# A change to a kernel

A Trainium2 kernel in Tile for eight cores. Each change is traced through the code before it is run; then its result is given, and at the end why.

## The inputs

From the reference program:

~~~python
kernel_name = 'mk_seq_postln_d1_jaxref_r4_01a5a1'
~~~

The reference program's inputs, by name, type and shape, before any split over the cores:

~~~text
L0_attn_x: bfloat16 [8, 512, 256]
L0_attn_Wkqv: bfloat16 [4, 256, 768]
L0_attn_Wm1: bfloat16 [4, 256, 512]
L0_attn_bm1: bfloat16 [4, 512]
L0_attn_Wm2: bfloat16 [4, 256, 256]
L0_attn_bm2: bfloat16 [4, 256]
L0_attn_gn_g: bfloat16 [4, 256]
L0_attn_gn_b: bfloat16 [4, 256]
L0_attn_Wf1: bfloat16 [4, 256, 512]
L0_attn_bf1: bfloat16 [4, 512]
L0_attn_Wf2: bfloat16 [4, 512, 256]
L0_attn_bf2: bfloat16 [4, 256]
L0_attn_ln_g: bfloat16 [4, 256]
L0_attn_ln_b: bfloat16 [4, 256]
L0_ffn_Wr: bfloat16 [256, 8]
L0_ffn_br: bfloat16 [8]
L0_ffn_W1: bfloat16 [8, 256, 1024]
L0_ffn_b1: bfloat16 [8, 1024]
L0_ffn_W2: bfloat16 [8, 1024, 256]
L0_ffn_b2: bfloat16 [8, 256]
~~~

## The kernel

This version passes the check below.

~~~python
import numpy as np
import concourse.bass as bass
from concourse import mybir
BF = mybir.dt.bfloat16
F32 = mybir.dt.float32
HF = mybir.dt.float16
I32 = mybir.dt.int32
ALU = mybir.AluOpType
ACTF = mybir.ActivationFunctionType
AX = mybir.AxisListType
L, T, D = 4, 512, 256
E, F = 8, 1024
H = 256
QM, QA, QB, QK = 1597263007.0, -3.2380736180447443, 4.713306446460327, 6.127038652446029
QC = QK ** -0.5
def input_shard_spec():
    return {"L0_attn_x": (("core_a", "core_b", "hbm"), None, None)}
def kernel(tc, ins, outs):
    nc = tc.nc
    out = outs[0]
    PE, ACT, DVE, POOL, SP = nc.tensor, nc.scalar, nc.vector, nc.gpsimd, nc.sync
    x_in = ins["L0_attn_x"]
    W1, W2, Wr = ins["L0_ffn_W1"], ins["L0_ffn_W2"], ins["L0_ffn_Wr"]
    rn_np = np.ascontiguousarray((1.0 + np.sqrt(np.arange(T, dtype=np.float32))).astype(np.float32).reshape(4, 128).T)
    rn_dram = nc.inline_tensor(rn_np, name="rn_tab")
    kt_np = np.zeros((1, 3, 2, 8), dtype=np.float32)
    kt_np[0, 0] = 1.0 / np.arange(1, 9, dtype=np.float32)
    kt_np[0, 1] = -kt_np[0, 0]
    kt_np[0, 2] = 1.0
    kt_np[0, 2, :, 0] = 0.0
    k_dram = nc.inline_tensor(kt_np.reshape(1, 48), name="k_tab")
    with (
        tc.sbuf_pool(name="const", bufs=1) as const,
        tc.sbuf_pool(name="wts", bufs=1) as wts,
        tc.sbuf_pool(name="act", bufs=2) as act,
        tc.sbuf_pool(name="small", bufs=4) as small,
        tc.psum_pool(name="ps", bufs=1) as psp,
    ):
        def psA(shape, dtype=F32):
            return psp.tile(shape, dtype, tag="pa", name="pa", bufs=4)
        def psB(shape, dtype=F32):
            return psp.tile(shape, dtype, tag="pb", name="pb", bufs=4)
        def rsqrt(vk, n):
            z, w, t, r = (small.tile([128, n], F32, name=f"rq{i}_{n}") for i in range(4))
            DVE.tensor_scalar(z[:].bitcast(I32), vk.bitcast(I32), -0.5, QM, op0=ALU.mult, op1=ALU.add)
            if n == 1:
                DVE.scalar_tensor_tensor(w[:], in0=z[:], scalar=z[:, 0:1], in1=vk, op0=ALU.mult, op1=ALU.mult)
            else:
                DVE.tensor_mul(w[:], z[:], z[:])
                DVE.tensor_mul(w[:], w[:], vk)
            DVE.scalar_tensor_tensor(t[:], in0=w[:], scalar=QA, in1=w[:], op0=ALU.add, op1=ALU.mult)
            i = DVE.scalar_tensor_tensor(r[:], in0=t[:], scalar=QB, in1=z[:], op0=ALU.add, op1=ALU.mult)
            return r, i
        def order(later, earlier):
            tc.add_manual_dep(later.ins, earlier.ins.name, mybir.DependencyInfo(mybir.DependencyClass.NoSync, mybir.DependencyReason.DATA), reason="order")
        pe_order = tc.manual_schedule(engines={mybir.EngineType.PE})
        identf = const.tile([128, 128], F32, name="identf")
        POOL.memset(identf[:], 1.0)
        POOL.affine_select(out=identf[:], in_=identf[:], compare_op=ALU.is_equal, fill=0.0, base=0, pattern=[[-1, 128]], channel_multiplier=1)
        ident = const.tile([128, 128], BF, name="ident")
        DVE.tensor_copy(ident[:], identf[:])
        identh = const.tile([128, 128], HF, name="identh")
        DVE.tensor_copy(identh[:], identf[:])
        mask3 = const.tile([128, 384], F32, name="mask3")
        POOL.memset(mask3[:], 1.0)
        for b in (0, 256):
            POOL.affine_select(out=mask3[:, b:b + 128], in_=mask3[:, b:b + 128], compare_op=ALU.is_ge, fill=0.0, base=0, pattern=[[1, 128]], channel_multiplier=-1)
        epsc = const.tile([128, 2], F32, name="epsc")
        DVE.memset(epsc[:, 0:1], 0.0)
        DVE.memset(epsc[:, 1:2], 1e-5)
        ones = const.tile([128, 1], HF, name="ones")
        DVE.memset(ones[:], 1.0)
        onesp = const.tile([128, 128], F32, name="onesp")
        DVE.memset(onesp[:], 1.0 / 128.0)
        junk = const.tile([128, 512], BF, name="junk")
        DVE.memset(junk[:], 0.0)
        def warm(n, behind=None):
            p = psA([128, 512])
            for _ in range(n):
                i = PE.matmul(p[:], lhsT=junk[:, 0:128], rhs=junk[:], start=True, stop=True, skip_group_check=True)
                if behind is not None:
                    order(i, behind)
        x0N = const.tile([128, 4, D], BF, name="x0N")
        wsb = {}
        def loadw(name, key, l, cols, kc, eng=SP):
            t = wts.tile([128, kc, cols], BF, name=f"{key}_{l}")
            eng.dma_start(out=t[:], in_=ins["L0_attn_" + name][l].rearrange("(c p) n -> p c n", p=128))
            wsb[key, l] = t
        SP.dma_start(out=x0N[:, 0:2, :], in_=x_in[0, 0:H].rearrange("(c p) d -> p c d", p=128))
        loadw("Wkqv", "kqv", 0, 768, 2)
        SP.dma_start(out=x0N[:, 2:4, :], in_=x_in[0, H:T].rearrange("(c p) d -> p c d", p=128))
        names = [("L0_attn_bm1", 16), ("L0_attn_bm2", 8), ("L0_attn_gn_g", 8), ("L0_attn_gn_b", 8),
                 ("L0_attn_bf1", 16), ("L0_attn_bf2", 8), ("L0_attn_ln_g", 8), ("L0_attn_ln_b", 8)]
        rowsA = const.tile([80, 128], BF, name="rowsA")
        off = {}
        o = 0
        for n, r in names:
            off[n] = o
            o += r
        o = 0
        loadw("Wm1", "m1", 0, 512, 2)
        loadw("Wm2", "m2", 0, 256, 2)
        loadw("Wf1", "f1", 0, 512, 2)
        loadw("Wf2", "f2", 0, 256, 4)
        for i, (n, r) in enumerate(names):
            (POOL if i % 2 else SP).dma_start(out=rowsA[o:o + r, :], in_=ins[n].rearrange("l (c p) -> (l c) p", p=128))
            o += r
        rn = const.tile([128, 4], F32, name="rn")
        POOL.dma_start(out=rn[:], in_=rn_dram[:])
        lgr = const.tile([128, L, D], BF, name="lgr")
        lbr = const.tile([128, L, D], BF, name="lbr")
        POOL.dma_start(out=lgr[:].rearrange("p l d -> p (l d)"), in_=ins["L0_attn_ln_g"].rearrange("(o l) d -> o (l d)", o=1).partition_broadcast(128))
        POOL.dma_start(out=lbr[:].rearrange("p l d -> p (l d)"), in_=ins["L0_attn_ln_b"].rearrange("(o l) d -> o (l d)", o=1).partition_broadcast(128))
        lg3, lb3 = lgr[:, 3, :], lbr[:, 3, :]
        rowsB = const.tile([64, 128], BF, name="rowsB")
        for l in range(1, L):
            loadw("Wkqv", "kqv", l, 768, 2)
            loadw("Wm1", "m1", l, 512, 2)
            loadw("Wm2", "m2", l, 256, 2)
            loadw("Wf1", "f1", l, 512, 2)
            loadw("Wf2", "f2", l, 256, 4)
        ktab = const.tile([128, 3, 2, 8], F32, name="ktab")
        br_bc = const.tile([128, E], BF, name="br_bc")
        wr_sb = const.tile([128, 2, E], BF, name="wr_sb")
        b2_sb = const.tile([E, D], BF, name="b2_sb")
        SP.dma_start(out=rowsB[:], in_=ins["L0_ffn_b1"].rearrange("e (c p) -> (e c) p", p=128))
        SP.dma_start(out=ktab[:].rearrange("p a t k -> p (a t k)"), in_=k_dram[:].partition_broadcast(128))
        SP.dma_start(out=br_bc[:], in_=ins["L0_ffn_br"].rearrange("(o e) -> o e", o=1).partition_broadcast(128))
        SP.dma_start(out=wr_sb[:], in_=Wr.rearrange("(c p) e -> p c e", p=128))
        SP.dma_start(out=b2_sb[:], in_=ins["L0_ffn_b2"][:, :])
        w1_sb, w2_sb = [], []
        for e in range(E):
            t = wts.tile([128, 2, F], BF, name=f"w1_{e}")
            SP.dma_start(out=t[:], in_=W1[e].rearrange("(c p) n -> p c n", p=128))
            w1_sb.append(t)
            t = wts.tile([128, F // 128, D], BF, name=f"w2_{e}")
            SP.dma_start(out=t[:], in_=W2[e].rearrange("(c p) n -> p c n", p=128))
            w2_sb.append(t)
        pe_order.__enter__()
        ACT.preload_act_table(ACTF.Silu)
        warm(4)
        x0T = [const.tile([128, 2, H], HF, name=f"x0T{h}") for h in range(2)]
        for h in range(2):
            p = psA([128, 2, H], BF)
            for c in range(2):
                for t in range(2):
                    PE.transpose(p[:, c, t * 128:(t + 1) * 128], x0N[:, 2 * h + t, c * 128:(c + 1) * 128], ident[:])
            DVE.tensor_copy(x0T[h][:], p[:])
        cols = const.tile([128, 80], F32, name="cols")
        gbf = const.tile([128, 8], F32, name="gbf")
        bf2b = const.tile([128, 8], BF, name="bf2b")
        bm2b = const.tile([128, 8], BF, name="bm2b")
        gnc = const.tile([128, 8], F32, name="gnc")
        def columns():
            pb = psA([128, 128], BF)
            PE.transpose(pb[:, 0:80], rowsA[:], ident[0:80, 0:80])
            DVE.tensor_copy(cols[:], pb[:, 0:80])
            DVE.tensor_add(gbf[:], grp("L0_attn_gn_b"), grp("L0_attn_bf2"))
            DVE.tensor_copy(bf2b[:], grp("L0_attn_bf2"))
            DVE.tensor_copy(bm2b[:], grp("L0_attn_bm2"))
            DVE.tensor_scalar_mul(gnc[:], grp("L0_attn_gn_g"), QC)
        def col(n, l, c, per=2):
            i = off[n] + l * per + c
            return cols[:, i:i + 1]
        def grp(n, cnt=8):
            return cols[:, off[n]:off[n] + cnt]
        x0lb = [const.tile([128, 2, D], HF, name=f"x0lb{h}") for h in range(2)]
        for h in range(2):
            for t in range(2):
                POOL.tensor_add(x0lb[h][:, t, :], x0N[:, 2 * h + t, :], lb3)
        x1N = [const.tile([128, 2, D], HF, name=f"x1N{h}") for h in range(2)]
        def norm_stats(ps, behind=(None, None)):
            s6 = small.tile([128, 2, 6], F32, name="s6")
            m2 = small.tile([128, 2, 2], F32, name="m2")
            for t in range(2):
                i = DVE.bn_stats(s6[:, t, :], ps[t])
                if behind[t] is not None:
                    order(i, behind[t])
                DVE.bn_aggr(m2[:, t, :], s6[:, t, :])
            vk = small.tile([128, 2], F32, name="vk")
            DVE.tensor_scalar(vk[:], m2[:, :, 1], 1e-5, QK, op0=ALU.add, op1=ALU.mult)
            r, i = rsqrt(vk[:], 2)
            return m2, r, i
        x1T = [const.tile([128, 2, H], HF, name=f"x1T{h}") for h in range(2)]
        class Layer:
            def __init__(self, l, xT):
                self.l, self.xT = l, xT
                self.W, self.m1, self.m2, self.f1, self.f2 = (wsb[k, l] for k in ("kqv", "m1", "m2", "f1", "f2"))
                self.kT, self.qT, self.v, self.sd, self.rd, self.rvN, self.rvT, self.u, self.hgb, self.y, self.g, self.nat, self.x = ({} for _ in range(13))
                self.ft = {}
                self.ps = {}
            def fold_turn(self, parts):
                for i, key in parts:
                    p = psA([128, 2, D], BF)
                    for o in range(2):
                        for c in range(2):
                            PE.transpose(p[:, o, c * 128:(c + 1) * 128], self.W[:, c, i * D + o * 128:i * D + (o + 1) * 128], ident[:])
                    t = act.tile([128, 2, D], BF, name=f"fold{key}", bufs=1)
                    ACT.copy(t[:], p[:])
                    self.ft[key] = t
            def fold_qk(self):
                p = psA([128, 2, D])
                for d in range(2):
                    for o in range(2):
                        PE.matmul(p[:, d, :], lhsT=self.ft["q"][:, o, d * 128:(d + 1) * 128], rhs=self.ft["k"][:, o, :],
                                  start=(o == 0), stop=(o == 1), skip_group_check=True)
                self.A = act.tile([128, 2, D], HF, name="foldA", bufs=1)
                ACT.mul(self.A[:], p[:], 1.0 / 16.0)
            def fold_vm(self):
                ps = []
                for d in range(2):
                    p = (psA if d else psB)([128, 2 * D])
                    for o in range(2):
                        PE.matmul(p[:], lhsT=self.ft["v"][:, o, d * 128:(d + 1) * 128], rhs=self.m1[:, o, :], start=(o == 0), stop=(o == 1))
                    ps.append(p)
                self.vm_psum = ps
            def fold_vm_copy(self, after):
                m1 = act.tile([128, 2, 2 * D], HF, name="foldM", bufs=1)
                for d in range(2):
                    order(DVE.tensor_copy(m1[:, d, :], self.vm_psum[d][:]), after)
                self.m1 = m1
            def query(self, h):
                p = psA([128, 2, H])
                for c in range(2):
                    for m in range(2):
                        PE.matmul(p[:, m, :], lhsT=self.A[:, c, m * 128:(m + 1) * 128], rhs=self.xT[h][:, c, :],
                                  start=(c == 0 and m == 0), stop=(c == 1), skip_group_check=True)
                self.qT[h] = act.tile([128, 2, H], HF, name=f"qT{h}", bufs=1)
                (ACT.copy if h else DVE.tensor_copy)(self.qT[h][:], p[:])
            def values(self, h):
                n = act.tile([128, 2, D], HF, name=f"v{h}", bufs=1)
                if h == 0:
                    for t in range(2):
                        POOL.tensor_mul(n[:, t, :], self.nat_in[h][:, t, :], lgr[:, self.l - 1, :])
                        self.v_done = POOL.tensor_add(n[:, t, :], n[:, t, :], lbr[:, self.l - 1, :])
                else:
                    DVE.tensor_mul(n[:], self.nat_in[h][:], lgr[:, self.l - 1:self.l, :].to_broadcast([128, 2, D]))
                    DVE.tensor_add(n[:], n[:], lbr[:, self.l - 1:self.l, :].to_broadcast([128, 2, D]))
                self.v[h] = n
            def kq(self, h):
                for dst, base, nm in ((self.kT, 0, "kT"), (self.qT, 256, "qT")):
                    p = psA([128, 2, H])
                    for m in range(2):
                        for c in range(2):
                            PE.matmul(p[:, m, :], lhsT=self.W[:, c, base + m * 128:base + (m + 1) * 128], rhs=self.xT[h][:, c, :],
                                      start=(c == 0), stop=(c == 1), skip_group_check=True)
                    dst[h] = act.tile([128, 2, H], HF, name=nm + str(h), bufs=1)
                    if base == 0:
                        ACT.copy(dst[h][:], p[:])
                    else:
                        DVE.tensor_scalar_mul(dst[h][:], p[:], 1.0 / 16.0)
            def residual(self, h):
                hg = act.tile([128, 2, H], HF, name=f"hgb{h}", bufs=1)
                for c in range(2):
                    i = POOL.tensor_scalar_add(hg[:, c, :], self.xT[h][:, c, :], gbf[:, self.l * 2 + c:self.l * 2 + c + 1])
                    if self.l:
                        order(i, self.v_done)
                self.hgb[h] = hg
            def diag(self, h):
                p = psA([128, 384])
                for j, (a, b, o0) in enumerate(((0, H, 0), (128, H, H))):
                    for c in range(2):
                        PE.matmul(p[:, o0:o0 + b - a], lhsT=self.kT[h][:, c, j * 128:(j + 1) * 128], rhs=self.qT[h][:, c, a:b],
                                  start=(c == 0), stop=(c == 1), skip_group_check=True)
                s = act.tile([128, 384], HF, name=f"sd{h}", bufs=1)
                i = DVE.tensor_mul(s[:], p[:], mask3[:])
                self.sd[h] = s
            def cross(self):
                p = psA([128, 2, H])
                for j in range(2):
                    for c in range(2):
                        PE.matmul(p[:, j, :], lhsT=self.kT[0][:, c, j * 128:(j + 1) * 128], rhs=self.qT[1][:, c, :],
                                  start=(c == 0), stop=(c == 1), skip_group_check=True)
                self.so = act.tile([128, 2, H], HF, name="so", bufs=1)
                ACT.copy(self.so[:], p[:])
            def vproj(self, h):
                p = psA([128, 2, D])
                for t in range(2):
                    for c in range(2):
                        PE.matmul(p[:, t, :], lhsT=self.xT[h][:, c, t * 128:(t + 1) * 128], rhs=self.W[:, c, 512:768],
                                  start=(c == 0), stop=(c == 1), skip_group_check=True)
                self.v[h] = act.tile([128, 2, D], HF, name=f"v{h}", bufs=1)
                ACT.copy(self.v[h][:], p[:])
            def blocks(self, h, i):
                own = [(self.v[h][:, 0, :], self.sd[h][:, i * 128:i * 128 + 128])]
                if i == 1:
                    own.append((self.v[h][:, 1, :], self.sd[h][:, H:384]))
                if h == 1:
                    own = [(self.v[0][:, j, :], self.so[:, j, i * 128:i * 128 + 128]) for j in range(2)] + own
                return own
            def denom(self, h):
                p = psA([128, 2])
                for i in range(2):
                    bl = self.blocks(h, i)
                    for k, (_, s) in enumerate(bl):
                        PE.matmul(p[:, i:i + 1], lhsT=s, rhs=ones[:], start=(k == 0), stop=(k == len(bl) - 1), skip_group_check=True)
                r = small.tile([128, 2], F32, name=f"rd{h}")
                DVE.tensor_reduce(out=r[:], in_=p[:].unsqueeze(2), axis=AX.X, op=ALU.add, apply_absolute_value=True)
                DVE.tensor_max(r[:], r[:], rn[:, 2 * h:2 * h + 2])
                DVE.reciprocal(r[:], r[:])
                self.rd[h] = r
            def mix(self, h):
                ps = [psA([128, D])[:] for _ in range(2)]
                n = act.tile([128, 2, D], HF, name=f"rvN{h}", bufs=1)
                for i in range(2):
                    bl = self.blocks(h, i)
                    for k, (v, s) in enumerate(bl):
                        PE.matmul(ps[i], lhsT=s, rhs=v, start=(k == 0), stop=(k == len(bl) - 1), skip_group_check=True)
                for i in range(2):
                    if i == 1:
                        ACT.mul(n[:, i, :], ps[i], self.rd[h][:, i:i + 1])
                    else:
                        DVE.tensor_scalar_mul(n[:, i, :], ps[i], self.rd[h][:, i:i + 1])
                self.rvN[h] = n
            def turn(self, h):
                p = psA([128, 2, H], HF)
                for c in range(2):
                    for t in range(2):
                        PE.transpose(p[:, c, t * 128:(t + 1) * 128], self.rvN[h][:, t, c * 128:(c + 1) * 128], identh[:])
                t = act.tile([128, 2, H], HF, name=f"rvT{h}", bufs=1)
                self.turned = DVE.tensor_copy(t[:], p[:])
                self.rvT[h] = t
            def gated(self, h):
                sg = act.tile([128, 2, H], HF, name=f"sg{h}", bufs=1)
                u = act.tile([128, 2, H], HF, name=f"uT{h}", bufs=1)
                for gate in (1, 0):
                    if gate and h == 0:
                        p = [psB([128, H])[:] for _ in range(2)]
                    else:
                        bank = psB([128, 2, H])
                        p = [bank[:, f, :] for f in range(2)]
                    for f in range(2):
                        o0 = gate * 256 + f * 128
                        for c in range(2):
                            PE.matmul(p[f], lhsT=self.m1[:, c, o0:o0 + 128], rhs=self.rvT[h][:, c, :],
                                      start=(c == 0), stop=(c == 1), skip_group_check=True)
                    if gate:
                        for f in range(2):
                            self.silu = ACT.activation(sg[:, f, :], p[f], ACTF.Silu, bias=col("L0_attn_bm1", self.l, 2 + f, 4))
                    else:
                        self.gated_in = p, sg, u
            def gate_mul(self, h):
                p, sg, u = self.gated_in
                for f in range(2):
                    i = DVE.scalar_tensor_tensor(u[:, f, :], in0=p[f], scalar=col("L0_attn_bm1", self.l, f, 4), in1=sg[:, f, :], op0=ALU.add, op1=ALU.mult)
                self.u[h] = u
            def pre_norm(self):
                self.st = small.tile([128, 3, 6], F32, name="st")
                self.pm = [[], []]
                self.pst = psA([128, 2])
                PE.matmul(self.pst[:], lhsT=onesp[:], rhs=epsc[:], start=True, stop=False)
            def proj_bias(self, h):
                if h == 1:
                    bank = psB([128, 2, H])
                    pm = [bank[:, m, :] for m in range(2)]
                else:
                    pm = [psB([128, H])[:] for m in range(2)]
                for m in range(2):
                    b = self.l * 2 + m
                    PE.matmul(pm[m], lhsT=ident[:], rhs=bm2b[:, b:b + 1].to_broadcast([128, H]), start=(m == 0 or h == 0), stop=False, skip_group_check=True)
                self.pm[h] = pm
                if h == 1:
                    self.bank = bank
            def proj(self, h):
                pm = self.pm[h]
                for c in range(2):
                    for m in range(2):
                        PE.matmul(pm[m], lhsT=self.m2[:, c, m * 128:(m + 1) * 128], rhs=self.u[h][:, c, :],
                                  start=False, stop=(c == 1), skip_group_check=True)
                if h == 1:
                    DVE.bn_stats(self.st[:, 0, :], self.bank[:].rearrange("p m t -> p (m t)"))
                else:
                    for m in range(2):
                        DVE.bn_stats(self.st[:, 1 + m, :], pm[m])
                self.pm[h] = pm
            def ffn_bias(self):
                self.bfc = small.tile([128, 4], F32, name="bfc")
                pb = psA([128, 4])
                for f in range(4):
                    for c in range(2):
                        PE.matmul(pb[:, f:f + 1], lhsT=self.f1[:, c, f * 128:(f + 1) * 128], rhs=bf2b[:, self.l * 2 + c:self.l * 2 + c + 1], start=(c == 0), stop=(c == 1), skip_group_check=True)
                o0 = off["L0_attn_bf1"] + self.l * 4
                DVE.tensor_sub(self.bfc[:], cols[:, o0:o0 + 4], pb[:])
            def norm(self, nxt):
                order(ACT.preload_act_table(ACTF.Gelu), self.silu)
                mv = small.tile([128, 2], F32, name="mv")
                DVE.bn_aggr(mv[:], self.st[:].rearrange("p a b -> p (a b)"))
                DVE.scalar_tensor_tensor(mv[:, 1:2], in0=mv[:, 0:1], scalar=mv[:, 0:1], in1=mv[:, 1:2], op0=ALU.mult, op1=ALU.add)
                PE.matmul(self.pst[:], lhsT=onesp[:], rhs=mv[:], start=False, stop=True)
                self.ffn_bias()
                if nxt:
                    nxt.fold_vm()
                    warm(3)
                else:
                    warm(8)
                gs = small.tile([128, 2], F32, name="gs")
                DVE.tensor_copy(gs[:], self.pst[:])
                var = small.tile([128, 1], F32, name="var")
                DVE.scalar_tensor_tensor(var[:], in0=gs[:, 0:1], scalar=gs[:, 0:1], in1=gs[:, 1:2], op0=ALU.mult, op1=ALU.subtract, reverse1=True)
                gcol = gnc[:, self.l * 2:self.l * 2 + 2]
                nbs = small.tile([128, 2], F32, name="nbs")
                DVE.tensor_scalar(nbs[:], gcol, gs[:, 0:1], -1.0, op0=ALU.mult, op1=ALU.mult)
                rst, _ = rsqrt(var[:], 1)
                yt = [act.tile([128, 2, H], HF, name=f"yt{h}", bufs=1) for h in range(2)]
                for h in range(2):
                    y = act.tile([128, 2, H], HF, name=f"yT{h}", bufs=1)
                    for m in range(2):
                        ACT.activation(yt[h][:, m, :], self.pm[h][m], ACTF.Identity, bias=nbs[:, m:m + 1], scale=gcol[:, m:m + 1])
                    for m in range(2):
                        self.normed = DVE.scalar_tensor_tensor(y[:, m, :], in0=yt[h][:, m, :], scalar=rst[:, 0:1], in1=self.hgb[h][:, m, :], op0=ALU.mult, op1=ALU.add)
                    self.y[h] = y
            def ffn_in(self, h):
                g = act.tile([128, 4, H], BF, name=f"gT{h}", tag="g2k", bufs=4)
                ps = [psA([128, 2, H]) for _ in range(2)]
                steps = [(c, f) for c in range(2) for f in range(4)] if h == 0 else [(c, f) for f in range(4) for c in range(2)]
                for c, f in steps:
                    PE.matmul(ps[f // 2][:, f % 2, :], lhsT=self.f1[:, c, f * 128:(f + 1) * 128], rhs=self.y[h][:, c, :],
                              start=(c == 0 and f % 2 == 0), stop=(c == 1), skip_group_check=True)
                for f in range(4):
                    self.gelu = ACT.activation(g[:, f, :], ps[f // 2][:, f % 2, :], ACTF.Gelu, bias=self.bfc[:, f:f + 1])
                self.g[h] = g
            def ffn_out(self, h):
                ps = []
                for t in range(2):
                    p = psB([128, D])
                    ts = slice(t * 128, (t + 1) * 128)
                    for c in range(2):
                        PE.matmul(p[:, c * 128:(c + 1) * 128], lhsT=self.y[h][:, c, ts], rhs=identh[:], start=(c == 0), stop=False, skip_group_check=True)
                    for k in range(4):
                        PE.matmul(p[:], lhsT=self.g[h][:, k, ts], rhs=self.f2[:, k, :], start=False, stop=(k == 3), skip_group_check=True)
                    ps.append(p[:])
                self.ps[h] = ps
            def layer_norm_all(self):
                s6 = small.tile([128, 4, 6], F32, name="s6a")
                m2 = small.tile([128, 4, 2], F32, name="m2a")
                for i in range(4):
                    DVE.bn_stats(s6[:, i, :], self.ps[i // 2][i % 2])
                    DVE.bn_aggr(m2[:, i, :], s6[:, i, :])
                vk = small.tile([128, 4], F32, name="vka")
                DVE.tensor_scalar(vk[:], m2[:, :, 1], 1e-5, QK, op0=ALU.add, op1=ALU.mult)
                rs, _ = rsqrt(vk[:], 4)
                nb = small.tile([128, 4], F32, name="nba")
                DVE.scalar_tensor_tensor(nb[:], in0=m2[:, :, 0], scalar=-1.0, in1=rs[:], op0=ALU.mult, op1=ALU.mult)
                for h in (1, 0):
                    nat = act.tile([128, 2, D], HF, name=f"xh{h}", bufs=1)
                    i = 2 * h
                    ACT.activation(nat[:, 1, :], self.ps[h][1], ACTF.Identity, bias=nb[:, i + 1:i + 2], scale=rs[:, i + 1:i + 2])
                    DVE.tensor_scalar(nat[:, 0, :], self.ps[h][0], m2[:, i, 0:1], rs[:, i:i + 1], op0=ALU.subtract, op1=ALU.mult)
                    self.nat[h] = nat
            def layer_norm(self, h):
                ps = self.ps[h]
                m2, rs, i = norm_stats(ps, (self.first, self.first) if h else (None, None))
                nat = act.tile([128, 2, D], HF, name=f"xh{h}", bufs=1)
                nb = small.tile([128, 1], F32, name="nb")
                DVE.scalar_tensor_tensor(nb[:], in0=m2[:, 1, 0:1], scalar=-1.0, in1=rs[:, 1:2], op0=ALU.mult, op1=ALU.mult)
                ACT.activation(nat[:, 1, :], ps[1], ACTF.Identity, bias=nb[:, 0:1], scale=rs[:, 1:2])
                self.first = DVE.tensor_scalar(nat[:, 0, :], ps[0], m2[:, 0, 0:1], rs[:, 0:1], op0=ALU.subtract, op1=ALU.mult)
                if self.l == L - 1:
                    DVE.tensor_mul(nat[:], nat[:], lg3.unsqueeze(1).to_broadcast([128, 2, D]))
                    DVE.tensor_add(nat[:], nat[:], x0lb[h][:])
                    m2, rs, _ = norm_stats([nat[:, t, :] for t in range(2)])
                    for t in range(2):
                        i = DVE.tensor_scalar(x1N[h][:, t, :], nat[:, t, :], m2[:, t, 0:1], rs[:, t:t + 1], op0=ALU.subtract, op1=ALU.mult)
                    nat = x1N[h]
                    self.first = i
                self.nat[h] = nat
            def out(self, h):
                x = act.tile([128, 2, H], HF, name=f"xT{h}") if self.l < L - 1 else x1T[h]
                for c in range(2):
                    pt = psA([128, H], HF)
                    for t in range(2):
                        PE.transpose(pt[:, t * 128:(t + 1) * 128], self.nat[h][:, t, c * 128:(c + 1) * 128], identh[:])
                    if self.l == L - 1:
                        (ACT.copy if c else DVE.tensor_copy)(x[:, c, :], pt[:])
                    elif c:
                        ACT.activation(x[:, c, :], pt[:], ACTF.Identity, bias=col("L0_attn_ln_b", self.l, c), scale=col("L0_attn_ln_g", self.l, c))
                    else:
                        DVE.tensor_scalar(x[:, c, :], pt[:], col("L0_attn_ln_g", self.l, c), col("L0_attn_ln_b", self.l, c), op0=ALU.mult, op1=ALU.add)
                self.x[h] = x
        prev = None
        for l in range(L):
            if l == 0:
                y = Layer(l, dict(enumerate(x0T)))
                warm(4)
                y.kq(0)
                y.kq(1)
                y.vproj(0)
                y.cross()
                y.vproj(1)
            else:
                y = nxt
                prev.out(1)
                prev.out(0)
                y.xT, y.nat_in = prev.x, prev.nat
                for h in range(2):
                    y.kT[h] = y.xT[h]
                y.query(1)
                y.values(0)
                y.query(0)
                y.values(1)
                y.cross()
            y.diag(1)
            y.diag(0)
            y.denom(1)
            y.denom(0)
            y.mix(1)
            y.mix(0)
            if l == 0:
                columns()
            for h in range(2):
                y.residual(h)
            nxt = Layer(l + 1, None) if l < L - 1 else None
            if nxt:
                nxt.fold_turn([(1, "q")])
            y.turn(1)
            y.turn(0)
            if nxt:
                nxt.fold_turn([(0, "k")])
            y.gated(1)
            y.gate_mul(1)
            y.gated(0)
            y.gate_mul(0)
            y.pre_norm()
            y.proj_bias(1)
            y.proj(1)
            y.proj_bias(0)
            y.proj(0)
            if nxt:
                nxt.fold_qk()
                nxt.fold_turn([(2, "v")])
            else:
                warm(3)
            y.norm(nxt)
            if nxt:
                nxt.fold_vm_copy(y.normed)
            y.ffn_in(0)
            y.ffn_in(1)
            if l < L - 1:
                order(ACT.preload_act_table(ACTF.Silu), y.gelu)
                y.ffn_out(0)
                y.ffn_out(1)
                y.layer_norm_all()
                warm(9)
            else:
                y.ffn_out(0)
                y.layer_norm(0)
                y.ffn_out(1)
                y.layer_norm(1)
                warm(14)
                y.out(0)
            prev = y
        pb = psA([128, 128], BF)
        PE.transpose(pb[:, 0:64], rowsB[:], ident[0:64, 0:64])
        b1c = const.tile([128, 64], F32, name="b1c")
        DVE.tensor_copy(b1c[:], pb[:, 0:64])
        wrh = const.tile([128, 2, E], BF, name="wrh")
        POOL.tensor_scalar_mul(wrh[:], wr_sb[:], 0.5)
        brh = const.tile([128, 2, E], F32, name="brh")
        POOL.tensor_scalar_mul(brh[:], br_bc[:].unsqueeze(1).to_broadcast([128, 2, E]), 0.5)
        gate = [const.tile([128, 2, E], F32, name=f"gate{h}") for h in range(2)]
        acc = [const.tile([128, 2, D], F32, name=f"acc{h}") for h in range(2)]
        def router(h):
            S = [128, 2, E]
            p = psA(S)
            for t in range(2):
                for c in range(2):
                    PE.matmul(p[:, t, :], lhsT=x1T[h][:, c, t * 128:(t + 1) * 128], rhs=wrh[:, c, :], start=(c == 0), stop=(c == 1), skip_group_check=True)
            X = small.tile([128, 2, 2, E], F32, name="rX", bufs=2)
            DVE.tensor_add(X[:, 0], p[:], brh[:])
            for t in range(2):
                DVE.max(X[:, 1, t, :], X[:, 0, t, :])
            mx = small.tile([128, 2], F32, name="rmx", bufs=2)
            DVE.tensor_copy(mx[:], X[:, 1, :, 0])
            C = small.tile([128, 2, 2, E], F32, name="rC", bufs=2)
            for k in range(2):
                DVE.tensor_tensor(X[:, k], X[:, k], mx[:].unsqueeze(2).to_broadcast(S), op=ALU.subtract)
            DVE.tensor_copy(C[:, 0], X[:, 1])
            DVE.tensor_mul(C[:, 1], X[:, 1], X[:, 1])
            PS = small.tile([128, 2, 2, E], F32, name="rP", bufs=2)
            for k in range(2):
                DVE.tensor_tensor_scan(PS[:, k].rearrange("p t k -> p (t k)"), ktab[:, 2].rearrange("p t k -> p (t k)"),
                                       C[:, k].rearrange("p t k -> p (t k)"), 0.0, op0=ALU.mult, op1=ALU.add)
            mean = small.tile(S, F32, name="rmean", bufs=2)
            DVE.tensor_mul(mean[:], PS[:, 0], ktab[:, 0])
            a = small.tile(S, F32, name="ra", bufs=2)
            DVE.scalar_tensor_tensor(a[:], in0=PS[:, 1], scalar=1.0, in1=ktab[:, 1], op0=ALU.subtract, op1=ALU.mult)
            dl = small.tile(S, F32, name="rdl", bufs=2)
            DVE.tensor_mul(dl[:], mean[:], mean[:])
            DVE.tensor_add(dl[:], dl[:], a[:])
            DVE.tensor_scalar(dl[:], dl[:], 1e-30, QK, op0=ALU.max, op1=ALU.mult)
            dlf = dl[:].rearrange("p t k -> p (t k)")
            z, _ = rsqrt(dlf, 2 * E)
            DVE.scalar_tensor_tensor(dlf, in0=dlf, scalar=1.0 / QK, in1=z[:], op0=ALU.mult, op1=ALU.mult)
            tau = small.tile(S, F32, name="rtau", bufs=2)
            DVE.tensor_sub(tau[:], mean[:], dl[:])
            ok = small.tile(S, F32, name="rok", bufs=2)
            DVE.tensor_tensor(ok[:], tau[:], X[:, 1], op=ALU.is_le)
            DVE.scalar_tensor_tensor(tau[:], in0=tau[:], scalar=1.0, in1=ok[:], op0=ALU.add, op1=ALU.mult)
            taus = small.tile([128, 2], F32, name="rtaus", bufs=2)
            DVE.reduce_max(taus[:], tau[:], axis=AX.X)
            pr = small.tile(S, F32, name="rpr", bufs=2)
            DVE.scalar_tensor_tensor(pr[:], in0=X[:, 0], scalar=1.0, in1=taus[:].unsqueeze(2).to_broadcast(S), op0=ALU.add, op1=ALU.subtract)
            DVE.scalar_tensor_tensor(pr[:], in0=pr[:], scalar=0.0, in1=pr[:], op0=ALU.max, op1=ALU.mult)
            sm = small.tile([128, 2], F32, name="rsm", bufs=2)
            DVE.reduce_sum(sm[:], pr[:], axis=AX.X)
            DVE.reciprocal(sm[:], sm[:])
            DVE.tensor_tensor(pr[:], pr[:], sm[:].unsqueeze(2).to_broadcast(S), op=ALU.mult)
            DVE.scalar_tensor_tensor(gate[h][:], in0=pr[:], scalar=1e-9, in1=pr[:], op0=ALU.is_gt, op1=ALU.mult)
            gb = small.tile(S, BF, name="rgb", bufs=2)
            DVE.tensor_copy(gb[:], gate[h][:])
            return gb
        def acc_start(h, gb):
            pt = psA([E, H], BF)
            for t in range(2):
                PE.transpose(pt[:, t * 128:(t + 1) * 128], gb[:, t, :], ident[:])
            gt = small.tile([E, H], BF, name="rgt", bufs=2)
            DVE.tensor_copy(gt[:], pt[:])
            p = psA([128, 2, D])
            for t in range(2):
                PE.matmul(p[:, t, :], lhsT=gt[:, t * 128:(t + 1) * 128], rhs=b2_sb[:], start=True, stop=True, skip_group_check=True)
            DVE.tensor_add(acc[h][:], p[:], x1N[h][:])
        def hidden(e, h, t0, n):
            hT = act.tile([128, F // 128, n], BF, name=f"hT{n}", tag="h4k" if n == 256 else "g2k", bufs=2 if n == 256 else 4)
            per = 512 // n
            for fg in range(F // 128 // per):
                p = psA([128, per, n])
                for i in range(per):
                    f = fg * per + i
                    for c in range(2):
                        PE.matmul(p[:, i, :], lhsT=w1_sb[e][:, c, f * 128:(f + 1) * 128], rhs=x1T[h][:, c, t0:t0 + n],
                                  start=(c == 0), stop=(c == 1), skip_group_check=True)
                for i in range(per):
                    f = fg * per + i
                    b = b1c[:, e * 8 + f:e * 8 + f + 1]
                    if f % 4 == 3 and (h or e > 2):
                        DVE.tensor_scalar(hT[:, f, :], p[:, i, :], b, 0.0, op0=ALU.add, op1=ALU.max)
                    else:
                        ACT.activation(hT[:, f, :], p[:, i, :], ACTF.Relu, bias=b)
            return hT
        def mix_mm(e, h, t0, n, hT):
            k = n // 128
            p = psB([128, k, D])
            for t in range(k):
                for f in range(F // 128):
                    PE.matmul(p[:, t, :], lhsT=hT[:, f, t * 128:(t + 1) * 128], rhs=w2_sb[e][:, f, :],
                              start=(f == 0), stop=(f == 7), skip_group_check=True)
            return p
        def mix_add(e, h, t0, n, p):
            for t in range(n // 128):
                tt = t0 // 128 + t
                DVE.scalar_tensor_tensor(acc[h][:, tt, :], in0=p[:, t, :], scalar=gate[h][:, tt, e:e + 1], in1=acc[h][:, tt, :], op0=ALU.mult, op1=ALU.add)
        groups = [(0, 0, 256), (1, 0, 128), (1, 128, 128)]
        seq = [(g, e) for g in range(3) for e in range(E)]
        every0 = const.tile([128, 8, 2 * D], BF, name="every0")
        def finish(g):
            h, t0, n = groups[g]
            k = n // 128
            t1 = t0 // 128
            mine = small.tile([128, k, D], BF, name=f"mine{g}", bufs=1)
            s6 = small.tile([128, k, 6], F32, name=f"fs{k}")
            m2 = small.tile([128, k, 2], F32, name=f"fm{k}")
            for t in range(k):
                DVE.bn_stats(s6[:, t, :], acc[h][:, t1 + t, :])
                DVE.bn_aggr(m2[:, t, :], s6[:, t, :])
            vk = small.tile([128, k], F32, name=f"fv{k}")
            DVE.tensor_scalar(vk[:], m2[:, :, 1], 1e-5, QK, op0=ALU.add, op1=ALU.mult)
            z, _ = rsqrt(vk[:], k)
            for t in range(k):
                DVE.tensor_scalar(mine[:, t, :], acc[h][:, t1 + t, :], m2[:, t, 0:1], z[:, t:t + 1], op0=ALU.subtract, op1=ALU.mult)
            ev = every0 if g == 0 else act.tile([128, 8, D], BF, name=f"every{g}", tag="h4k", bufs=2)
            with tc.collective(replica_groups=[list(range(8))], shared_outs=[ev[:]], sems=1) as cc:
                (recv,) = cc.sems
                cc.remote_dma_broadcast_einops(ev[:], mine[:].rearrange("p c d -> p (c d)"), remote_sem=recv, repeat="R p f -> S p R f")
                cc.wait_inc(recv, 16, acquire=[ev[:]])
            a = h * H + t0
            for t in range(k):
                (SP if t == 0 else ACT).dma_start(out=out[:, a + t * 128:a + (t + 1) * 128].rearrange("r p d -> p r d"), in_=ev[:, :, t * D:(t + 1) * D])
        gb0 = router(0)
        hid = {seq[0]: hidden(0, *groups[0])}
        for i, (g, e) in enumerate(seq):
            if i + 1 < len(seq):
                g2, e2 = seq[i + 1]
                hid[g2, e2] = hidden(e2, *groups[g2])
            if i == 1:
                prev.out(1)
            if i == 2:
                acc_start(0, gb0)
                gb1 = router(1)
            if i == 5:
                acc_start(1, gb1)
            if e == 0 and g == 0:
                held = []
            ys = mix_mm(e, *groups[g], hid.pop((g, e)))
            if i < 2:
                held.append((e, *groups[g], ys))
            else:
                for a in held:
                    mix_add(*a)
                held = []
                mix_add(e, *groups[g], ys)
            if e == E - 1:
                finish(g)
        pe_order.__exit__(None, None, None)
~~~

## The check

Each version is built for the chip and then run in the instruction-level simulator with its race detector on. The run must end, and the outputs must be finite and agree with the reference within bounds. A version can fail by a data race, a semaphore race, a deadlock, NaN or inf, wrong values, a read of memory that it has not written, or a refusal by the build. The simulator fills memory that was never written with NaN and refuses most reads of bytes that still belong to an earlier tile. Tile gives a tile its slot at its first write; tiles of one tag take their slots in the order in which the code first writes them, while other ready work may be reordered; a deadlock over slots is found when the kernel is built. The race detector takes semaphore waits and drains, with what follows from them, as order. Queue order serves between TensorE's matmuls and transposes, except in the row-tile case below; on another engine it does not order a compute instruction's write after an earlier compute instruction's read, whatever the distance. It also counts as data races, when nothing orders them, two engines on one PSUM bank and 32-partition quadrant, reads included; two matmuls from different row tiles of one tiling mode into one bank and quadrant; and two Pool instructions in which different Q7 cores both read or both write the same 16 partitions, the cores being counted from each operand's start partition. A wait on an engine's compute instruction covers its earlier compute instructions. Most reads of SBUF or PSUM bytes last written under another tensor's name are refused, padding included.

## Change 1, to the kernel above

~~~diff
--- before.py
+++ after.py
@@ -74,8 +74,8 @@
         DVE.memset(onesp[:], 1.0 / 128.0)
         junk = const.tile([128, 512], BF, name="junk")
         DVE.memset(junk[:], 0.0)
-        def warm(n, behind=None):
-            p = psA([128, 512])
+        def warm(n, behind=None, pool=psA):
+            p = pool([128, 512])
             for _ in range(n):
                 i = PE.matmul(p[:], lhsT=junk[:, 0:128], rhs=junk[:], start=True, stop=True, skip_group_check=True)
                 if behind is not None:
@@ -187,11 +187,10 @@
                 self.l, self.xT = l, xT
                 self.W, self.m1, self.m2, self.f1, self.f2 = (wsb[k, l] for k in ("kqv", "m1", "m2", "f1", "f2"))
                 self.kT, self.qT, self.v, self.sd, self.rd, self.rvN, self.rvT, self.u, self.hgb, self.y, self.g, self.nat, self.x = ({} for _ in range(13))
-                self.ft = {}
-                self.ps = {}
-            def fold_turn(self, parts):
+                self.ft, self.ps, self.pm = {}, {}, {}
+            def fold_turn(self, parts, pool):
                 for i, key in parts:
-                    p = psA([128, 2, D], BF)
+                    p = pool([128, 2, D], BF)
                     for o in range(2):
                         for c in range(2):
                             PE.transpose(p[:, o, c * 128:(c + 1) * 128], self.W[:, c, i * D + o * 128:i * D + (o + 1) * 128], ident[:])
@@ -199,7 +198,7 @@
                     ACT.copy(t[:], p[:])
                     self.ft[key] = t
             def fold_qk(self):
-                p = psA([128, 2, D])
+                p = psB([128, 2, D])
                 for d in range(2):
                     for o in range(2):
                         PE.matmul(p[:, d, :], lhsT=self.ft["q"][:, o, d * 128:(d + 1) * 128], rhs=self.ft["k"][:, o, :],
@@ -209,7 +208,7 @@
             def fold_vm(self):
                 ps = []
                 for d in range(2):
-                    p = (psA if d else psB)([128, 2 * D])
+                    p = psB([128, 2 * D])
                     for o in range(2):
                         PE.matmul(p[:], lhsT=self.ft["v"][:, o, d * 128:(d + 1) * 128], rhs=self.m1[:, o, :], start=(o == 0), stop=(o == 1))
                     ps.append(p)
@@ -345,16 +344,14 @@
                     i = DVE.scalar_tensor_tensor(u[:, f, :], in0=p[f], scalar=col("L0_attn_bm1", self.l, f, 4), in1=sg[:, f, :], op0=ALU.add, op1=ALU.mult)
                 self.u[h] = u
             def pre_norm(self):
-                self.st = small.tile([128, 3, 6], F32, name="st")
-                self.pm = [[], []]
                 self.pst = psA([128, 2])
                 PE.matmul(self.pst[:], lhsT=onesp[:], rhs=epsc[:], start=True, stop=False)
             def proj_bias(self, h):
                 if h == 1:
-                    bank = psB([128, 2, H])
+                    bank = psA([128, 2, H])
                     pm = [bank[:, m, :] for m in range(2)]
                 else:
-                    pm = [psB([128, H])[:] for m in range(2)]
+                    pm = [psA([128, H])[:] for m in range(2)]
                 for m in range(2):
                     b = self.l * 2 + m
                     PE.matmul(pm[m], lhsT=ident[:], rhs=bm2b[:, b:b + 1].to_broadcast([128, H]), start=(m == 0 or h == 0), stop=False, skip_group_check=True)
@@ -363,6 +360,8 @@
                     self.bank = bank
             def proj(self, h):
                 pm = self.pm[h]
+                if h == 1:
+                    self.st = small.tile([128, 3, 6], F32, name="st")
                 for c in range(2):
                     for m in range(2):
                         PE.matmul(pm[m], lhsT=self.m2[:, c, m * 128:(m + 1) * 128], rhs=self.u[h][:, c, :],
@@ -390,9 +389,9 @@
                 self.ffn_bias()
                 if nxt:
                     nxt.fold_vm()
-                    warm(3)
+                    warm(3, pool=psB)
                 else:
-                    warm(8)
+                    warm(8, pool=psB)
                 gs = small.tile([128, 2], F32, name="gs")
                 DVE.tensor_copy(gs[:], self.pst[:])
                 var = small.tile([128, 1], F32, name="var")
@@ -480,7 +479,8 @@
         prev = None
         for l in range(L):
             if l == 0:
-                y = Layer(l, dict(enumerate(x0T)))
+                layers = [Layer(i, dict(enumerate(x0T))) for i in range(L)]
+                y = layers[0]
                 warm(4)
                 y.kq(0)
                 y.kq(1)
@@ -488,7 +488,7 @@
                 y.cross()
                 y.vproj(1)
             else:
-                y = nxt
+                y = layers[l]
                 prev.out(1)
                 prev.out(0)
                 y.xT, y.nat_in = prev.x, prev.nat
@@ -509,27 +509,27 @@
                 columns()
             for h in range(2):
                 y.residual(h)
-            nxt = Layer(l + 1, None) if l < L - 1 else None
-            if nxt:
-                nxt.fold_turn([(1, "q")])
+            nxt = layers[l + 1] if l < L - 1 else None
+            if l == 0:
+                nxt.fold_turn([(1, "q")], psA)
             y.turn(1)
             y.turn(0)
-            if nxt:
-                nxt.fold_turn([(0, "k")])
+            if l == 0:
+                nxt.fold_turn([(0, "k")], psB)
+            y.proj_bias(1)
             y.gated(1)
             y.gate_mul(1)
             y.gated(0)
             y.gate_mul(0)
-            y.pre_norm()
-            y.proj_bias(1)
             y.proj(1)
             y.proj_bias(0)
+            y.pre_norm()
             y.proj(0)
             if nxt:
+                nxt.fold_turn([(2, "v")], psB)
                 nxt.fold_qk()
-                nxt.fold_turn([(2, "v")])
             else:
-                warm(3)
+                warm(3, pool=psB)
             y.norm(nxt)
             if nxt:
                 nxt.fold_vm_copy(y.normed)
@@ -540,7 +540,11 @@
                 y.ffn_out(0)
                 y.ffn_out(1)
                 y.layer_norm_all()
-                warm(9)
+                if l + 2 < L:
+                    layers[l + 2].fold_turn([(1, "q"), (0, "k")], psA)
+                    warm(6)
+                else:
+                    warm(9)
             else:
                 y.ffn_out(0)
                 y.layer_norm(0)
~~~

### Trace

1. Hunks in order, no judgement.
 - `warm` gains `pool=psA`, so its tag is "pa" or "pb".
 - `Layer.__init__` makes `ft`, `ps`, `pm` dicts; `fold_turn` takes `pool`.
 - `fold_qk` and both halves of `fold_vm` allocate from psB.
 - `pre_norm` drops `st` and `pm`. `proj_bias` allocates from psA (one tile for h=1, two for h=0). `proj(1)` makes `st`.
 - `norm`'s warms go to psB.
 - All four Layers are built at l == 0; later layers use `layers[l]`.
 - The q/k folds of layer 1 stay in layer 0 (psA, psB). `proj_bias(1)` moves before `gated(1)`, `pre_norm` after `proj_bias(0)`, fold "v" before `fold_qk`.
 - At the end of layers 0 and 1, the q/k folds of l+2 run from psA, then `warm(6)`.

2. Who makes each fold, by trip? l=0: layer 1 gets q, k, v, `fold_qk`, `fold_vm`; at the end `0+2<4`, so layer 2 gets q and k. l=1: layer 2 gets v, A and M; at the end `3<4`, so layer 3 gets q and k. l=2: layer 3 gets v, A and M; `4<4` is false, so `warm(9)`. l=3: `nxt` is None, and only `warm(3, pool=psB)` runs there. So `self.A`, read in `query` at l=1,2,3, is always set, and each `ft` key precedes its read. The constructor needs `wsb[k, l]` for all l; the weight loops fill those keys before the layer loop. `fold_turn` reads only `self.W`, so the placeholder `xT` is harmless; `y.xT, y.nat_in = prev.x, prev.nat` replaces it.

3. Can the single slot of `foldq` or `foldk` be overwritten too soon? Layer 2's copy comes at the end of layer 0, and layer 1's copy was last read by `nxt.fold_qk()` earlier in that layer. All readers precede the new first write, so the release is possible and Tile orders ACT's copy behind the PE reads. `foldv` is written at l+1's fold, after `fold_vm` of layer l. `foldA` and `foldM` keep their places relative to `query` and `gated`. No hazard.

4. Attribute order. `self.pm[h] = pm` in `proj_bias` precedes `proj(h)`, whose calls follow. `self.st` is created in `proj(1)`, which runs before `proj(0)`; slices 0, 1 and 2 are all written before `bn_aggr`. `self.pst` is created before `norm`. `bm2b` is written in `columns()`, called at l=0 after `mix(0)` and before the earlier `proj_bias(1)`. So no unwritten bytes are read.

5. psA slots in the middle of a layer (four). After `turn(1)` and `turn(0)`, whose tiles free at DVE's copies, `proj_bias(1)` takes `bank`. Then come pm0, pm1 and `pst`: four live tiles, the whole tag. Next comes `ffn_bias`, with `pb = psA([128, 4])`, a fifth. PE follows code order, so it stands at `pb` until a slot frees. Does a freeing read depend on anything later on PE? `pst` frees at `DVE.tensor_copy(gs[:], self.pst[:])`, which needs only the second `pst` matmul, issued before `ffn_bias`. `bank` frees after the yt activations, which need `nbs`, from `gs` and `gnc`. Neither needs `bfc`, `fold_vm` or the warm.

6. But DVE's `tensor_sub(self.bfc[:], ..., pb[:])` precedes the `gs` copy in the text. Would it block DVE, making a cycle? Only PE is under `manual_schedule(engines={mybir.EngineType.PE})`; on DVE other ready work may go ahead. The subtraction is not ready while `pb` has no slot, whereas the `gs` copy is. So `gs` is placed first, `pst` is released, and `pb` gets its slot. If `pb` were instead to take the oldest slot, it would wait for yt, which is also independent of it. The question closes by waiting, not by a cycle.

7. The rest of psA: `ffn_in(0)` needs two tiles. yt[0] reads pm0 and pm1 and frees them, and y[0] must precede `ffn_in(0)` anyway. `ffn_in(1)` can take the slots of `bank` and of `pb` after the subtraction, or those freed by the h=0 Gelus. The end-of-layer folds take two slots and free at ACT copies; `warm(6)` has no reader. `prev.out` then follows. The chain has no back edge.

8. psB, l=0: fold k (freed by ACT copy), gated(1) two banks, gated(0) two single tiles plus one bank. That last needs a slot released by Silu or `gate_mul`, whose inputs are already on PE. Then fold v, `fold_qk` (needs `ft["v"]` not at all), vm0, vm1 and warm. `ffn_out` keeps four tiles live until `layer_norm_all`, so vm0 and vm1 must free: `fold_vm_copy` is ordered after `y.normed`, which needs pm, yt, rst and hgb, not `ffn_out`. Acyclic. Last layer: `warm(3)` and `warm(8)` in psB have no readers, and four `ffn_out` tiles follow.

9. Accumulation bits. The Trainium skill's PSUM page says a first matmul clears the written-bits over its whole bank in the quadrants written, not the data. `proj_bias(1)` starts only at m=0; m=1 finds clear bits and overwrites its columns. The open group then spans `gated`, but those matmuls sit in psB banks and every tile is padded to its own bank, so nobody clears these bits before `proj(1)` adds with `start=False`. h=0 has two separate banks, each with start. `pst` likewise stays alone; its first group writes zero and 1e-5/128·128 through `epsc`, as intended, before `mv` is added. Values stay the same.

10. Conflicts and legality. `fold_vm` f32 `[128, 512]` is 2 KiB, one bank; BF folds fit in half a bank. Total 4+4=8 banks. All new PSUM readers are ACT or DVE, none Pool. `bank` is read by DVE `bn_stats` and ACT yt on the same tile; Tile orders same-bank pairs within a tensor. New matmuls contract over 128 rows, so no row tiles differ. Semaphores by hand exist only in `finish`, which is untouched.

11. Weighing: the riskiest new access is `pb` as fifth psA tile while four are live; the `gs` copy, dependent only on an earlier matmul and free to go first on DVE, releases one. Nothing else was left open, so the version is expected to pass.

Verdict before the run: it passes the check (chance of passing: 88 in 100).

### Result

The version passed the check.

## Why change 1 passed

A near version deadlocked:

~~~text
concourse.bass_interp.DeadlockException: Deadlock detected!
Tile pa_1517 (needed by I-1518, InstMatmult from kernel.py::80) is waiting for a slot of tag 'pa' (without tag= or offset=, a tile's tag is its name) of pool 'ps' (bufs=4); all of that tag's slots are held by pa_1463, pa_1505, pa_1506, pa_1509.
If the tiles on a line above must be live at the same time, raise bufs= for their tag or give some of them another tag.
Core 0, ins I-1519, InstMatmult from kernel.py::80 deadlocked waiting for instruction I-1518, InstMatmult from kernel.py::80 to start in instruction I-1519
[cut]
~~~

From that version to this one:

~~~diff
--- before.py
+++ after.py
@@ -75,6 +75,6 @@
         junk = const.tile([128, 512], BF, name="junk")
         DVE.memset(junk[:], 0.0)
-        def warm(n, behind=None):
-            p = psA([128, 512])
+        def warm(n, behind=None, pool=psA):
+            p = pool([128, 512])
             for _ in range(n):
                 i = PE.matmul(p[:], lhsT=junk[:, 0:128], rhs=junk[:], start=True, stop=True, skip_group_check=True)
@@ -390,7 +390,7 @@
                 if nxt:
                     nxt.fold_vm()
-                    warm(3)
+                    warm(3, pool=psB)
                 else:
-                    warm(8)
+                    warm(8, pool=psB)
                 gs = small.tile([128, 2], F32, name="gs")
                 DVE.tensor_copy(gs[:], self.pst[:])
@@ -530,5 +530,5 @@
                 nxt.fold_qk()
             else:
-                warm(3)
+                warm(3, pool=psB)
             y.norm(nxt)
             if nxt:
~~~

The tightest place is the last layer between `y.proj(0)` and `y.norm(nxt)`. Tag "pa" has four slots, and `proj_bias(1)` (one tile), `proj_bias(0)` (two) and `pre_norm` (`pst`) hold all four. `pst` is freed by the `gs` copy, which needs the second `pst` matmul inside `norm`. The other three are last read by the yt activations, whose bias `nbs` comes from `gs`. So no "pa" slot opens before that matmul, and PE is under `manual_schedule`, hence in code order.

The line that keeps it right is `warm(3, pool=psB)` before `y.norm(nxt)`, with the new `pool` argument. In "pb", earlier tiles are released by Silu and `gate_mul`, whose inputs are already ahead on PE.

The near version had `warm(3)` there, in "pa". The ids fit: pa_1463 is `bank`, pa_1505 and pa_1506 the h=0 tiles, pa_1509 `pst`; one `pst` matmul, four `proj(0)` matmuls and two `bn_stats` lead to pa_1517. Its matmul I-1518 waits for a slot that only a later PE matmul can open.

The deciding rule comes from the code and the message: with PE order fixed, a tile whose first write is on PE cannot wait for a release that depends on a later PE instruction. Before change 1 the projection tiles were in "pb", so `pst` was the only one of these four tiles in "pa".

On a chip. No chip run of this version is shown, and a pass in the simulator leaves that open.

The trace in hindsight. The forecast was right. Steps 5 and 6 decided it: they counted four live "pa" tiles and asked whether any release depends on later PE work; `ffn_bias` comes after the second `pst` matmul, so `pb` can get a slot. The pass settles that doubt. Step 8 placed the last layer's warms in psB but said only that they "have no readers". It did not ask what the warm before `y.norm(nxt)` would meet in "pa", where the four tiles of step 5 stand and the second `pst` matmul is still to come. That is the place where the near version stopped, so the narrowest margin was passed without being tested.

To carry over. When a change moves long-lived PSUM tiles into a tag while PE order is fixed, take every tile of that tag that PE writes before the matmul which starts their release, filler matmuls included, and count it against `bufs`.
